# A change to a kernel

A Trainium2 kernel in raw Bass. Each change is traced through the code before it is run; then its result is given, and at the end why.

## The inputs

From the reference program:

~~~python
kernel_name = 'mk_xattn_ffn_d1_seqx_r8_f685d3'
~~~

The reference program's inputs, by name, type and shape:

~~~text
x: float32 [4, 256, 256]
ctx_512: float32 [4, 256, 64]
L0_xattn_Wq: float32 [64, 64]
L0_xattn_Wk: float32 [64, 64]
L0_xattn_gamma_raw: float32 []
L0_ffn_gate_w: float32 [8, 256]
L0_ffn_w1: float32 [8, 128, 256]
L0_ffn_w2: float32 [8, 256, 128]
L0_ffn_w3: float32 [8, 128, 256]
L0_ffn_ws1: float32 [128, 256]
L0_ffn_ws2: float32 [256, 128]
L0_ffn_ws3: float32 [128, 256]
~~~

## The kernel

This version passes the check below. Parts that the changes do not touch are left out, as marked.

~~~python
import concourse.bass as bass
from concourse import mybir
from contextlib import ExitStack
F32 = mybir.dt.float32
F32R = mybir.dt.float32r
ALU = mybir.AluOpType
ACT = mybir.ActivationFunctionType
P = 128
B = 4
LAST = B - 1
N = 256
D = 256
DC = 64
HEADS = 4
T = N // P
KD = D // P
E = 8
INTER = 128
TOPK = int(N * 0.3)
SIM_SCALE = 1.0 / (float(DC // HEADS) ** 0.5 * HEADS)
LOWEST = -3.0e38
ROUNDS = (TOPK + 7) // 8
KTH = (TOPK - 1) % 8
WINDOW = 24
AIM = TOPK - WINDOW // 2 - 1
FIRST_PIVOT = 0.6
DENSITY = 118.0
FILL = 6
SLOTS = 1 + E // 2
def experts_of(slot):
    return [0] if slot == 0 else [2 * slot - 1, 2 * slot]
def attention_ffn(nc, x, ctxT, wqkT, gamma, gateT, w1t, w3t, w2t, ws1t, ws3t, ws2t, out):
    es = ExitStack()
    with es:
        def sb(name, shape, dt=F32):
            return es.enter_context(nc.sbuf_tensor(name, shape, dt))
        def pb(name):
            return es.enter_context(nc.psum_tensor(name, [P, 512], F32))
        def sem(name):
            return es.enter_context(nc.semaphore(name))
# ... lines 41 to 46 left out
        up_raw = sb("up_raw", [P, 1 + E, 2, KD, INTER])
        up_hi = sb("up_hi", [P, 1 + E, 2, KD, INTER], F32R)
        up_lo = sb("up_lo", [P, 1 + E, 2, KD, INTER], F32R)
# ... lines 50 to 57 left out
        ones = sb("ones", [P, 1])
        above = sb("above", [P, T, WINDOW])
# ... lines 60 to 63 left out
        qkT = [sb(f"qkT_{b}", [DC, 2, N]) for b in range(B)]
        scores = [sb(f"scores_{b}", [P, T, N]) for b in range(B)]
        left = sb("left", [P, T, N])
        top8 = sb("top8", [P, T, 8])
        st0 = [sb(f"st0_{b}", [P, T, 6]) for b in range(B)]
        mv0 = [sb(f"mv0_{b}", [P, T, 2]) for b in range(B)]
# ... lines 70 to 76 left out
        pivot = [sb(f"pivot_{b}", [P, T]) for b in range(B)]
        delta = [sb(f"delta_{b}", [P, T]) for b in range(B)]
        first_delta = sb("first_delta", [P, T])
        count = sb("count", [P, T])
        over = sb("over", [P, T, N])
        near = sb("near", [P, T, WINDOW])
        place = sb("place", [P, T, WINDOW])
        hit = sb("hit", [P, 1])
        hits = sb("hits", [1, 1], mybir.dt.int32)
        kth_pick = sb("kth_pick", [P, T, WINDOW])
        kth = sb("kth", [P, T])
        sig = [sb(f"sig_{b}", [P, T, N]) for b in range(B)]
        masked = sb("masked", [P, T, N])
# ... lines 90 to 128 left out
        ps_a = pb("ps_a")
        ps_b = pb("ps_b")
        ps_h = [pb("ps_h0"), pb("ps_h1")]
        ps_u = [pb("ps_u0"), pb("ps_u1")]
        ps_c = pb("ps_c")
        ps_y = pb("ps_y")
        ps_qk = [ps_h[0], ps_h[1], ps_u[0], ps_a]
        ps_sim = [ps_b, ps_y, ps_h[0], ps_h[1]]
        ctx0_in = sem("ctx0_in")
        ctx_in = sem("ctx_in")
        x_in = [sem(f"x_in{b}") for b in range(B)]
# ... lines 140 to 143 left out
        dve_self = sem("dve_self")
# ... lines 145 to 148 left out
        above_ready = sem("above_ready")
# ... lines 150 to 153 left out
        w_hi = sem("w_hi")
        up_lo0_ready = sem("up_lo0_ready")
        dn_lo0_ready = sem("dn_lo0_ready")
        up_lo_ready = sem("up_lo_ready")
        dn_lo_ready = sem("dn_lo_ready")
        qk_ready = sem("qk_ready")
        qk_copied = sem("qk_copied")
        sim_ready = sem("sim_ready")
        sim_copied = sem("sim_copied")
        tanh_ready = sem("tanh_ready")
        sig_ready = sem("sig_ready")
        stats0_ready = sem("stats0_ready")
# ... lines 166 to 168 left out
        hit_ready = sem("hit_ready")
        hits_ready = sem("hits_ready")
        hits_taken = sem("hits_taken")
        fallback = [sem(f"fallback{b}") for b in range(B)]
# ... lines 173 to 228 left out
        def _(pool):
            done = [0]
            def link(ins):
                done[0] += 1
                ins.then_inc(pool_self, 1)
                pool.wait_ge(pool_self, done[0])
            def lower_up(s):
                a, z_ = 2 * s - 1, 2 * s + 1
                pool.wait_ge(w_hi, 2 * s + 1)
                nc.gpsimd.tensor_tensor(up_lo[:, a:z_], up_raw[:, a:z_], up_hi[:, a:z_].bitcast(F32),
                                        ALU.subtract).then_inc(up_lo_ready, 1)
            def lower_down(s):
                a, z_ = 2 * s - 1, 2 * s + 1
                pool.wait_ge(w_hi, 2 * s + 2)
                nc.gpsimd.tensor_tensor(dn_lo[:, a:z_], dn_raw[:, a:z_], dn_hi[:, a:z_].bitcast(F32),
                                        ALU.subtract).then_inc(dn_lo_ready, 1)
            def norm1(b):
                pool.wait_ge(stats1_ready, b + 1)
                link(nc.gpsimd.tensor_scalar(var1[:, :], mv1[b][:, :, 1], 1e-5, None, ALU.add))
                link(nc.gpsimd.tensor_tensor(rs1[:, :], var1[:, :], minus_half[:, :], ALU.pow))
                if b == 0:
                    pool.wait_ge(gamma_ready, 1)
                link(nc.gpsimd.tensor_scalar(c1[:, :], rs1[:, :], g_rest[:, 0:1], None, ALU.mult))
                nc.gpsimd.tensor_scalar(sc1[:, :], c1[:, :], 1.0, None, ALU.add)
                link(nc.gpsimd.tensor_tensor(mc1[:, :], mv1[b][:, :, 0], c1[:, :], ALU.mult))
                link(nc.gpsimd.tensor_scalar(bi1[:, :], mc1[:, :], -1.0, None, ALU.mult))
                for t in range(T):
                    last = nc.gpsimd.tensor_scalar(ln1[:, t, :], x_sb[:, b, t, :], sc1[:, t:t + 1],
                                                   bi1[:, t:t + 1], ALU.mult, ALU.add)
                last.then_inc(norm1_done, 1)
            def deviation0():
                pool.wait_ge(stats0_ready, 1)
                link(nc.gpsimd.tensor_tensor(dev[0][:, :], mv0[0][:, :, 1], plus_half[:, :], ALU.pow))
                nc.gpsimd.tensor_scalar(step[0][:, :], dev[0][:, :], 1.0 / DENSITY, None, ALU.mult).then_inc(pivot0_ready, 1)
            def first_pivot(b):
                pool.wait_ge(stats0_ready, b + 1)
                link(nc.gpsimd.tensor_tensor(dev[b][:, :], mv0[b][:, :, 1], plus_half[:, :], ALU.pow))
                nc.gpsimd.tensor_scalar(step[b][:, :], dev[b][:, :], 0.5 / DENSITY, None, ALU.mult)
                link(nc.gpsimd.tensor_scalar(offset[b][:, :], dev[b][:, :], -FIRST_PIVOT, None, ALU.mult))
                nc.gpsimd.tensor_tensor(neg_pivot[b][:, :], offset[b][:, :], mv0[b][:, :, 0], ALU.subtract)\
                    .then_inc(pivot0_ready, 1)
            def second_pivot(b):
                pool.wait_ge(balance_ready, b)
                link(nc.gpsimd.tensor_scalar(excess[b][:, :], balance[b][:, :], float(N - 2 * AIM), None, ALU.add))
                link(nc.gpsimd.tensor_tensor(delta[b][:, :], excess[b][:, :], step[b][:, :], ALU.mult))
                nc.gpsimd.tensor_tensor(pivot[b][:, :], delta[b][:, :], neg_pivot[b][:, :], ALU.subtract)\
                    .then_inc(pivot_ready, 1)
            def sigmoid(b):
                pool.wait_ge(tanh_ready, b + 1)
                nc.gpsimd.tensor_scalar(sig[b][:, :, :], sig[b][:, :, :], g_quarter[:, 0:1], g_quarter[:, 0:1],
                                        ALU.mult, ALU.add).then_inc(sig_ready, 1)
# ... lines 280 to 284 left out
            def norm2(b):
                pool.wait_ge(stats2_ready, b + 1)
                link(nc.gpsimd.tensor_scalar(var2[:, :], mv2[:, :, 1], 1e-5, None, ALU.add))
                nc.gpsimd.tensor_tensor(rs2[:, :], var2[:, :], minus_half[:, :], ALU.pow).then_inc(rs2_ready, 1)
            def exps(b):
                pool.wait_ge(lgd_ready, b + 1)
                nc.gpsimd.tensor_tensor(ex[:, :, :], euler[:, :, :], lgd[:, :, :], ALU.pow).then_inc(exp_ready, 1)
            def low_g(b, s):
                i = SLOTS * b + s
                w = N * len(experts_of(s))
                pool.wait_ge(ghi_ready, i + 1)
                nc.gpsimd.tensor_tensor(g_lo[i % 3][:, :w], gc[i % 2][:, :w], g_hi[i % 3][:, :w].bitcast(F32),
                                        ALU.subtract).then_inc(glo_ready, 1)
# ... lines 298 to 317 left out
            deviation0()
            norm1(0)
            sigmoid(0)
            lower_up(1)
            lower_up(2)
            lower_up(3)
            lower_down(1)
            norm2(0)
            first_pivot(1)
            sigmoid(1)
            sigmoid(2)
            second_pivot(1)
            first_pivot(2)
            lower_up(4)
            first_pivot(3)
            exps(0)
            norm1(1)
            second_pivot(2)
            low_g(0, 0)
# ... lines 337 to 369 left out
        def _(act):
            act.dma_start(wqk_sb[:, :, :], wqkT).then_inc(ctx0_in, 16)
            nc.scalar.preload_act_table(ACT.Silu)
            act.dma_start(gamma_sb[:, :], gamma.partition_broadcast(P)).then_inc(gamma_in, 16)
            act.dma_start(gate_sb[:, :, :], gateT).then_inc(gate_in, 16)
            def upper_parts(s):
                ps = experts_of(s)
                a, z_ = ps[0], ps[-1] + 1
                act.wait_ge(w_in[s], 48)
                nc.scalar.activation(up_hi[:, a:z_], up_raw[:, a:z_], ACT.Copy).then_inc(w_hi, 1)
                nc.scalar.activation(dn_hi[:, a:z_], dn_raw[:, a:z_], ACT.Copy).then_inc(w_hi, 1)
            def copy_qk(b):
                act.wait_ge(qk_ready, b + 1)
                for a in range(2):
                    nc.scalar.activation(qkT[b][:, a, :], ps_qk[b][a * DC:(a + 1) * DC, 0:N], ACT.Copy)\
                        .then_inc(qk_copied, 1)
            def copy_scores(b):
                v = ps_sim[b][:, :].rearrange("p (t n) -> p t n", t=T)
                for t in range(T):
                    act.wait_ge(sim_ready, b + 1)
                    nc.scalar.activation(scores[b][:, t, :], v[:, t, :], ACT.Copy).then_inc(sim_copied, 1)
                nc.scalar.activation(sig[b][:, :, :], v, ACT.Tanh, scale=SIM_SCALE / 2).then_inc(tanh_ready, 1)
            def balance_scores(b):
                act.wait_ge(pivot0_ready, b + 1)
                if b >= 2:
                    act.wait_ge(balance_ready, b - 1)
                for t in range(T):
                    last = nc.scalar.activation(sides[t][:, :], scores[b][:, t, :], ACT.Sign,
                                                bias=neg_pivot[b][:, t:t + 1], accum_out=balance[b][:, t:t + 1])
                last.then_inc(balance_ready, 1)
            def high_z(b):
                act.wait_ge(zT_ready, b + 1)
                if b >= 2:
                    act.wait_ge(u_ready, SLOTS * (b - 1))
                nc.scalar.activation(z_hi[b % 2][:, :, :], ps_b[:, :].rearrange("p (k n) -> p k n", k=KD),
                                     ACT.Copy).then_inc(zhi_ready, 1)
# ... lines 406 to 430 left out
            def tanh_gamma():
                act.wait_ge(gamma_in, 16)
                nc.scalar.activation(g_tanh[:, :], gamma_sb[:, :], ACT.Tanh, scale=0.5).then_inc(gamma_tanh, 1)
            def upper_gate():
                act.wait_ge(gate_in, 16)
                nc.scalar.activation(gate_r[:, :, 0, :], gate_sb[:, :, :], ACT.Copy).then_inc(gate_hi, 1)
            def round_pick():
                act.wait_ge(pick_ready, 1)
                nc.scalar.activation(pick_r[:, :, :], pick[:, :, :], ACT.Copy).then_inc(pick_rounded, 1)
            def high_last(n):
                i, cols = SLOTS * B - 1, slice(n * N, (n + 1) * N)
                act.wait_ge(gc_last, n + 1)
                act.wait_ge(down_done, i - 2)
                nc.scalar.activation(g_hi[i % 3][:, cols], gc[i % 2][:, cols], ACT.Copy).then_inc(ghi_last, 1)
            tanh_gamma()
            copy_qk(0)
            copy_scores(0)
            upper_gate()
            upper_parts(0)
            copy_qk(1)
            upper_parts(1)
            copy_qk(2)
            copy_scores(1)
            round_pick()
            upper_parts(2)
            copy_scores(2)
            upper_parts(3)
            copy_qk(3)
            copy_scores(3)
            high_z(0)
            balance_scores(1)
            upper_parts(4)
# ... lines 463 to 505 left out
        def _(dve):
            done = [0]
            near_mark = [0] * T
            def link(ins):
                done[0] += 1
                ins.then_inc(dve_self, 1)
                dve.wait_ge(dve_self, done[0])
            def stats(src, st, mv, ready):
                for t in range(T):
                    last = nc.vector.bn_stats(st[:, t, :], src[:, t, :])
# ... lines 516 to 518 left out
                last.then_inc(ready, 1)
            def norm1(b):
                dve.wait_ge(x_in[b], 16)
                stats(x_sb[:, b], st1[b], mv1[b], stats1_ready)
            def score_stats(b):
                for t in range(T):
                    dve.wait_ge(sim_copied, T * b + t + 1)
                    last = nc.vector.bn_stats(st0[b][:, t, :], scores[b][:, t, :])
                link(last)
                for t in range(T):
                    last = nc.vector.bn_aggr(mv0[b][:, t, :], st0[b][:, t, :])
                last.then_inc(stats0_ready, 1)
            def pivots0():
                dve.wait_ge(pivot0_ready, 1)
                link(nc.vector.scalar_tensor_tensor(pivot[0][:, :], dev[0][:, :], FIRST_PIVOT, mv0[0][:, :, 0],
                                                    ALU.mult, ALU.add))
                for t in range(T):
                    last = nc.vector.tensor_scalar(over[:, t, :], scores[0][:, t, :], pivot[0][:, t:t + 1], 0.0,
                                                   ALU.is_gt, ALU.add, accum_out=count[:, t:t + 1])
                link(last)
                link(nc.vector.scalar_tensor_tensor(first_delta[:, :], count[:, :], float(AIM), step[0][:, :],
                                                    ALU.subtract, ALU.mult))
                nc.vector.tensor_tensor(pivot[0][:, :], pivot[0][:, :], first_delta[:, :], ALU.add).then_inc(pivot_ready, 1)
            def drop_above(b):
                dve.wait_ge(pivot_ready, b + 1)
                for t in range(T):
                    last = nc.vector.tensor_scalar(over[:, t, :], scores[b][:, t, :], pivot[b][:, t:t + 1], 0.0,
                                                   ALU.is_gt, ALU.add, accum_out=count[:, t:t + 1])
                link(last)
                link(nc.vector.scalar_tensor_tensor(left[:, :, :], over[:, :, :], LOWEST, scores[b][:, :, :],
                                                    ALU.mult, ALU.add))
            def take_near(b, r):
                for t in range(T):
                    if r > 0:
                        dve.wait_ge(dve_self, near_mark[t])
                        nc.vector.match_replace(out=left[:, t, :], in_to_replace=near[:, t, 8 * r - 8:8 * r],
                                                in_values=left[:, t, :], imm_value=LOWEST).then_inc(dve_self, 1)
                        done[0] += 1
                        near_mark[t] = done[0]
                for t in range(T):
                    if r > 0:
                        dve.wait_ge(dve_self, near_mark[t])
                    nc.vector.max(near[:, t, 8 * r:8 * r + 8], left[:, t, :]).then_inc(dve_self, 1)
                    done[0] += 1
                    near_mark[t] = done[0]
            def pick_kth(b):
                dve.wait_ge(dve_self, near_mark[T - 1])
                dve.wait_ge(above_ready, 1)
                link(nc.vector.tensor_tensor(place[:, :, :], above[:, :, :],
                                             count[:, :].unsqueeze(2).broadcast_to([P, T, WINDOW]), ALU.is_equal))
                if b >= 1:
                    dve.wait_ge(hits_ready, b)
                nc.vector.tensor_reduce(hit[:, :], place[:, :, :], axis=mybir.AxisListType.XY, op=ALU.add)\
                    .then_inc(hit_ready, 1)
                last = nc.vector.tensor_tensor(kth_pick[:, :, :], near[:, :, :], place[:, :, :], ALU.mult)
                link(last)
                link(nc.vector.tensor_reduce(kth[:, :], kth_pick[:, :, :], axis=mybir.AxisListType.X, op=ALU.add))
            def check_hits(b):
                dve.wait_ge(hits_ready, b + 1)
                nc.vector.tensor_copy(hits[:, :], ps_c[0:1, 0:1]).then_inc(hits_taken, 1)
                dve.wait_ge(hits_taken, b + 1)
                all_hits = dve.value_load(hits[0:1, 0:1], min_val=0, max_val=N)
                with dve.If(all_hits < N):
                    n = 0
                    for r in range(ROUNDS):
                        src = scores[b] if r == 0 else left
                        for t in range(T):
                            if r > 0:
                                dve.wait_ge(fallback[b], n - 1)
                            nc.vector.max(top8[:, t, :], src[:, t, :]).then_inc(fallback[b], 1)
                            n += 1
                        if r == ROUNDS - 1:
                            break
                        for t in range(T):
                            dve.wait_ge(fallback[b], n - 1)
                            nc.vector.match_replace(out=left[:, t, :], in_to_replace=top8[:, t, :],
                                                    in_values=src[:, t, :], imm_value=LOWEST)\
                                .then_inc(fallback[b], 1)
                            n += 1
                    dve.wait_ge(fallback[b], n)
                    nc.vector.tensor_copy(kth[:, :], top8[:, :, KTH]).then_inc(fallback[b], 1)
                    dve.wait_ge(fallback[b], n + 1)
            def mask(b):
                dve.wait_ge(sig_ready, b + 1)
                for t in range(T):
                    nc.vector.scalar_tensor_tensor(masked[:, t, :], scores[b][:, t, :], kth[:, t:t + 1],
                                                   sig[b][:, t, :], ALU.is_ge, ALU.mult).then_inc(masked_ready, 1)
            def add_masked0():
                dve.wait_ge(norm1_done, 1)
                dve.wait_ge(masked_ready, T)
                nc.vector.tensor_tensor(base[:, :, :], ln1[:, :, :], masked[:, :, :], ALU.add).then_inc(base_ready, 1)
            def lower_up0():
                dve.wait_ge(w_hi, 1)
                nc.vector.tensor_tensor(up_lo[:, 0], up_raw[:, 0], up_hi[:, 0].bitcast(F32),
                                        ALU.subtract).then_inc(up_lo0_ready, 1)
            def lower_down0():
                dve.wait_ge(w_hi, 2)
                nc.vector.tensor_tensor(dn_lo[:, 0], dn_raw[:, 0], dn_hi[:, 0].bitcast(F32),
                                        ALU.subtract).then_inc(dn_lo0_ready, 1)
            def residual1(b):
                dve.wait_ge(maskT_ready, b + 1)
# ... lines 620 to 622 left out
                nc.vector.tensor_tensor(x1[b % 2][:, :, :], base[:, :, :],
                                        ps_a[:, :].rearrange("p (t n) -> p t n", t=T), ALU.add).then_inc(x1_ready, 1)
                dve.wait_ge(x1_ready, b + 1)
                stats(x1[b % 2], st2, mv2, stats2_ready)
            def norm2(b):
                dve.wait_ge(rs2_ready, b + 1)
                dve.wait_ge(stats2_ready, b + 1)
                for t in range(T):
                    nc.vector.tensor_scalar(z[:, t, :], x1[b % 2][:, t, :], mv2[:, t, 0:1], rs2[:, t:t + 1],
                                            ALU.subtract, ALU.mult).then_inc(z_ready, 1)
# ... lines 633 to 636 left out
            def route_a(b):
                if b == 0:
                    dve.wait_ge(consts_ready, 1)
                dve.wait_ge(logits_ready, b + 1)
                link(nc.vector.tensor_copy(lgp[:, :, :, :],
                                           ps_a[:, 0:T * 2 * E].rearrange("p (t a e) -> p t a e", t=T, a=2)))
                link(nc.vector.tensor_tensor(lgx[:, :, 0:E], lgp[:, :, 0, :], lgp[:, :, 1, :], ALU.add))
                for t in range(T):
                    last = nc.vector.max(lg8[:, t, :], lgx[:, t, 0:E])
                link(last)
                nc.vector.tensor_copy(take[:, :, 0:2], lg8[:, :, 0:2]).then_inc(dve_self, 1)
                done[0] += 1
                if b >= 1:
                    dve.wait_ge(exp_ready, b)
                nc.vector.tensor_tensor(lgd[:, :, :], lgx[:, :, 0:E], lg8[:, :, 0:1].broadcast_to([P, T, E]),
                                        ALU.subtract).then_inc(lgd_ready, 1)
                dve.wait_ge(dve_self, done[0])
                for t in range(T):
                    last = nc.vector.match_replace(out=rest[:, t, :], in_to_replace=take[:, t, :],
                                                   in_values=lgx[:, t, :], imm_value=LOWEST)
                link(last)
                link(nc.vector.tensor_tensor(chosen[:, :, :], lgx[:, :, 0:E], rest[:, :, 0:E], ALU.not_equal))
            def route_b(b):
                dve.wait_ge(exp_ready, b + 1)
                nc.vector.tensor_reduce(exs[:, :], ex[:, :, :], axis=mybir.AxisListType.X, op=ALU.add)\
                    .then_inc(dve_self, 1)
                done[0] += 1
                nc.vector.tensor_tensor(exc[:, :, :], ex[:, :, :], chosen[:, :, :], ALU.mult)
                dve.wait_ge(dve_self, done[0])
                link(nc.vector.reciprocal(exr[:, :], exs[:, :]))
                link(nc.vector.tensor_tensor(comb[:, :, :], exc[:, :, :],
                                             exr[:, :].unsqueeze(2).broadcast_to([P, T, E]), ALU.mult))
                link(nc.vector.tensor_copy(comb_r[:, :, 0, :], comb[:, :, :]))
                nc.vector.tensor_tensor(comb_r[:, :, 1, :], comb[:, :, :], comb_r[:, :, 0, :].bitcast(F32),
                                        ALU.subtract).then_inc(comb_ready, 1)
            def gate_values(b, s):
                i = SLOTS * b + s
                w = N * len(experts_of(s))
                dve.wait_ge(silu_ready, i + 1)
                dve.wait_ge(u_ready, i + 1)
                if s == 0:
                    if i >= 2:
                        dve.wait_ge(glo_ready, i - 1)
                    nc.vector.tensor_tensor(gc[i % 2][:, :w], sil[i % 2][:, :w], ps_u[i % 2][:, :w],
                                            ALU.mult).then_inc(prod_ready, 1)
                else:
                    if 4 * b + s > 2:
                        dve.wait_ge(gc_ready, 4 * b + max(s - 2, 0))
                    nc.vector.tensor_tensor(prod[i % 2][:, :w], sil[i % 2][:, :w], ps_u[i % 2][:, :w],
                                            ALU.mult).then_inc(prod_ready, 1)
            def weigh_values(b, s):
                i = SLOTS * b + s
                if i >= 2:
                    dve.wait_ge(glo_ready, i - 1)
                dve.wait_ge(prod_ready, i + 1)
                dve.wait_ge(spread_ready, 4 * b + s)
                nc.vector.tensor_tensor(gc[i % 2][:, :], prod[i % 2][:, :], ps_c[:, :], ALU.mult).then_inc(gc_ready, 1)
# ... lines 694 to 706 left out
            def residual2(b):
                dve.wait_ge(down_done, SLOTS * (b + 1))
                nc.vector.tensor_tensor(fin[b][:, :, :], x1[b % 2][:, :, :],
                                        ps_y[:, :].rearrange("p (t d) -> p t d", t=T), ALU.add).then_inc(fin_ready, 1)
            def gamma_parts():
                dve.wait_ge(gamma_tanh, 1)
                nc.vector.tensor_scalar(g_rest[:, :], g_tanh[:, :], -0.5, 0.5, ALU.mult, ALU.add)
                nc.vector.tensor_scalar(g_quarter[:, :], g_tanh[:, :], 0.125, 0.125, ALU.mult, ALU.add)\
                    .then_inc(gamma_ready, 1)
            def lower_gate():
                dve.wait_ge(gate_hi, 1)
                nc.vector.tensor_tensor(gate_r[:, :, 1, :], gate_sb[:, :, :], gate_r[:, :, 0, :].bitcast(F32),
                                        ALU.subtract).then_inc(gate_ready, 1)
            gamma_parts()
            norm1(0)
            norm1(1)
            score_stats(0)
            lower_up0()
            pivots0()
            drop_above(0)
            take_near(0, 0)
            take_near(0, 1)
            take_near(0, 2)
            pick_kth(0)
            check_hits(0)
            mask(0)
            lower_gate()
            add_masked0()
# ... lines 735 to 742 left out
            route_a(0)
            gate_values(0, 0)
            take_near(1, 0)
            take_near(1, 1)
            gate_values(0, 1)
            take_near(1, 2)
            route_b(0)
            pick_kth(1)
            gate_values(0, 2)
            check_hits(1)
            mask(1)
            weigh_values(0, 1)
            weigh_values(0, 2)
            residual1(1)
# ... lines 757 to 764 left out
            gate_values(1, 0)
            for b in range(1, LAST):
                take_near(b + 1, 0)
                take_near(b + 1, 1)
                route_a(b)
                take_near(b + 1, 2)
                gate_values(b, 1)
                pick_kth(b + 1)
                route_b(b)
                check_hits(b + 1)
                mask(b + 1)
                residual2(b - 1)
                gate_values(b, 2)
                weigh_values(b, 1)
# ... lines 779 to 807 left out
        def _(pe):
            def keep_warm(n):
                pe.wait_ge(ident_ready, 2)
                for _ in range(n):
                    nc.tensor.matmul(ps_u[1][:, 0:P], ident[:, :], ident[:, :], start=True, stop=True)
            def project(b):
                if b == 0:
                    pe.wait_ge(ctx0_in, 32)
                else:
                    pe.wait_ge(ctx_in, 16)
                nc.tensor.matmul(ps_qk[b][:, 0:N], wqk_sb[:, :, :].rearrange("p a c -> p (a c)"),
                                 ctx_sb[:, b * N:(b + 1) * N], start=True, stop=True).then_inc(qk_ready, 1)
            def similar(b):
                pe.wait_ge(qk_copied, 2 * b + 2)
                for t in range(T):
                    last = nc.tensor.matmul(ps_sim[b][:, t * N:(t + 1) * N], qkT[b][:, 0, t * P:(t + 1) * P],
                                            qkT[b][:, 1, :], start=True, stop=True)
                last.then_inc(sim_ready, 1)
            def sum_hits(b):
                if b >= 2:
                    pe.wait_ge(gc_ready, 4 * (b - 1))
                pe.wait_ge(ident_ready, 2)
                pe.wait_ge(above_ready, 1)
                pe.wait_ge(hit_ready, b + 1)
                nc.tensor.matmul(ps_c[0:1, 0:1], ones[:, :], hit[:, :], start=True, stop=True).then_inc(hits_ready, 1)
            def transpose_masked(b):
                if b == 0:
                    pe.wait_ge(qk_copied, 2 * B)
                for t in range(T):
                    pe.wait_ge(masked_ready, T * b + t + 1)
                    for j in range(T):
                        last = nc.tensor.transpose(ps_a[:, j * N + t * P:j * N + (t + 1) * P],
                                                   masked[:, t, j * P:(j + 1) * P], ident[:, :])
                last.then_inc(maskT_ready, 1)
            def transpose_z(b):
                if b == 0:
                    pe.wait_ge(tanh_ready, 1)
                else:
                    pe.wait_ge(zlo_ready, b)
                for t in range(T):
                    pe.wait_ge(z_ready, T * b + t + 1)
                    for k in range(KD):
                        last = nc.tensor.transpose(ps_b[:, k * N + t * P:k * N + (t + 1) * P],
                                                   z[:, t, k * P:(k + 1) * P], ident[:, :])
                last.then_inc(zT_ready, 1)
            def logits(b):
                pe.wait_ge(zhi_ready, b + 1)
                if b == 0:
                    pe.wait_ge(gate_ready, 1)
                pe.wait_ge(zlo_ready, b + 1)
                pe.wait_ge(x1_ready, b + 1)
                n = 0
                for zz in (z_hi, z_lo):
                    for k in range(KD):
                        last = nc.tensor.matmul(ps_a[0:2 * E, 0:N], gate_r[:, k, :, :].rearrange("p a e -> p (a e)"),
                                                zz[b % 2][:, k, :], start=(n == 0), stop=(n == 2 * KD - 1))
                        n += 1
                last.then_inc(lgT_ready, 1)
            def transpose_logits(b):
                pe.wait_ge(lgT_copied, b + 1)
                for t in range(T):
                    last = nc.tensor.transpose(ps_a[:, t * 2 * E:(t + 1) * 2 * E], lgT[:, t * P:(t + 1) * P],
                                               ident[0:2 * E, 0:2 * E])
                last.then_inc(logits_ready, 1)
# ... lines 872 to 878 left out
            def up(b, s):
                i = SLOTS * b + s
                if s == 0:
                    pe.wait_ge(zhi_ready, b + 1)
                if i < 2:
                    pe.wait_ge(tanh_ready, i + 3)
                if b == 0:
                    pe.wait_ge(w_hi, 2 * s + 2)
                    if s == 0:
                        pe.wait_ge(up_lo0_ready, 1)
                    else:
                        pe.wait_ge(up_lo_ready, s)
                if i >= 2:
                    pe.wait_ge(silu_ready, i - 1)
                    pe.wait_ge(prod_ready, i - 1)
                for a, (bank, ready) in enumerate(((ps_h, h_ready), (ps_u, u_ready))):
                    for n, e in enumerate(experts_of(s)):
                        dst = bank[i % 2][:, n * N:(n + 1) * N]
                        m = 0
                        for w, zz in ((up_hi, z_hi), (up_lo, z_hi), (up_hi, z_lo)):
                            if zz is z_lo:
                                pe.wait_ge(zlo_ready, b + 1)
                            for k in range(KD):
                                last = nc.tensor.matmul(dst, w[:, e, a, k, :], zz[b % 2][:, k, :],
                                                        start=(m == 0), stop=(m == 3 * KD - 1))
                                m += 1
                    last.then_inc(ready, 1)
# ... lines 906 to 925 left out
            def down(b, s):
                i = SLOTS * b + s
                if s == 0 and b >= 1:
                    pe.wait_ge(fin_ready, b)
                if b == 0 and s == 0:
                    pe.wait_ge(tanh_ready, 2)
                    pe.wait_ge(dn_lo0_ready, 1)
                elif b == 0:
                    pe.wait_ge(dn_lo_ready, s)
                pe.wait_ge(ghi_ready, i + 1)
                pe.wait_ge(glo_ready, i + 1)
                for n, e in enumerate(experts_of(s)):
                    last = down_expert(i, s, n, e)
                last.then_inc(down_done, 1)
# ... lines 940 to 944 left out
                last.then_inc(down_done, 1)
            keep_warm(5)
            project(0)
            keep_warm(2)
            keep_warm(1)
            similar(0)
            project(1)
            project(2)
            keep_warm(2)
            project(3)
            similar(1)
            keep_warm(3)
            similar(2)
            keep_warm(2)
            keep_warm(2)
            keep_warm(7)
            sum_hits(0)
            keep_warm(3)
            transpose_masked(0)
            keep_warm(7)
            similar(3)
            transpose_z(0)
            keep_warm(2)
            logits(0)
            up(0, 0)
            transpose_logits(0)
            keep_warm(5)
            up(0, 1)
            up(0, 2)
            up(0, 3)
            sum_hits(1)
            transpose_comb(0)
            spread(0, 1)
            down(0, 0)
# ... lines 979 to 984 left out
            for b in range(1, LAST):
                spread(b - 1, 4)
                down(b - 1, 2)
                up(b, 0)
                logits(b)
                up(b, 1)
                transpose_logits(b)
                down(b - 1, 3)
                up(b, 2)
                down(b - 1, 4)
                sum_hits(b + 1)
                transpose_comb(b)
                up(b, 3)
                spread(b, 1)
# ... lines 999 to 1026 left out
def kernel(**inputs):
# ... lines 1028 to 1049 left out
    args = [nc.dram_tensor(k, v.shape, mybir.dt.from_np(v.dtype), kind="ExternalInput").ap()
            for k, v in arrays.items()]
    args.append(nc.dram_tensor("out_x", (B, N, D), F32, kind="ExternalOutput").ap())
# ... lines 1053 to 1056 left out
~~~

## The check

Each version is built for the chip and then run in the instruction-level simulator with its race detector on. The run must end, and the outputs must be finite and agree with the reference within bounds. A version can fail by a data race, a semaphore race, a deadlock, NaN or inf, wrong values, a read of memory that it has not written, or a refusal by the build. The simulator fills memory that was never written with NaN and refuses most reads of bytes that still belong to an earlier tile.

## Change 1, to the kernel above

~~~diff
--- before.py
+++ after.py
@@ -80,7 +80,8 @@
         count = sb("count", [P, T])
         over = sb("over", [P, T, N])
         near = sb("near", [P, T, WINDOW])
-        place = sb("place", [P, T, WINDOW])
+        not_over = sb("not_over", [P, T])
+        in_window = sb("in_window", [P, T])
         hit = sb("hit", [P, 1])
         hits = sb("hits", [1, 1], mybir.dt.int32)
         kth_pick = sb("kth_pick", [P, T, WINDOW])
@@ -133,7 +134,10 @@
         ps_c = pb("ps_c")
         ps_y = pb("ps_y")
         ps_qk = [ps_h[0], ps_h[1], ps_u[0], ps_a]
-        ps_sim = [ps_b, ps_y, ps_h[0], ps_h[1]]
+        ps_first = [ps_c, ps_y]
+        ps_sim = [None, ps_b, ps_h[0], ps_h[1]]
+        def hits_at(b):
+            return (ps_a if b == 0 else ps_c)[0:1, 0:1]
         ctx0_in = sem("ctx0_in")
         ctx_in = sem("ctx_in")
         x_in = [sem(f"x_in{b}") for b in range(B)]
@@ -158,6 +162,10 @@
         dn_lo_ready = sem("dn_lo_ready")
         qk_ready = sem("qk_ready")
         qk_copied = sem("qk_copied")
+        k0_copied = sem("k0_copied")
+        first_sim = sem("first_sim")
+        first_stats = sem("first_stats")
+        count_ready = sem("count_ready")
         sim_ready = sem("sim_ready")
         sim_copied = sem("sim_copied")
         tanh_ready = sem("tanh_ready")
@@ -242,6 +250,10 @@
                 pool.wait_ge(w_hi, 2 * s + 2)
                 nc.gpsimd.tensor_tensor(dn_lo[:, a:z_], dn_raw[:, a:z_], dn_hi[:, a:z_].bitcast(F32),
                                         ALU.subtract).then_inc(dn_lo_ready, 1)
+            def lower_up0():
+                pool.wait_ge(w_hi, 1)
+                nc.gpsimd.tensor_tensor(up_lo[:, 0], up_raw[:, 0], up_hi[:, 0].bitcast(F32),
+                                        ALU.subtract).then_inc(up_lo0_ready, 1)
             def norm1(b):
                 pool.wait_ge(stats1_ready, b + 1)
                 link(nc.gpsimd.tensor_scalar(var1[:, :], mv1[b][:, :, 1], 1e-5, None, ALU.add))
@@ -318,19 +330,20 @@
             deviation0()
             norm1(0)
             sigmoid(0)
+            lower_up0()
             lower_up(1)
-            lower_up(2)
-            lower_up(3)
-            lower_down(1)
             norm2(0)
             first_pivot(1)
+            lower_up(2)
+            second_pivot(1)
             sigmoid(1)
+            lower_up(3)
+            first_pivot(2)
+            lower_down(1)
+            exps(0)
+            lower_up(4)
             sigmoid(2)
-            second_pivot(1)
-            first_pivot(2)
-            lower_up(4)
             first_pivot(3)
-            exps(0)
             norm1(1)
             second_pivot(2)
             low_g(0, 0)
@@ -378,6 +391,14 @@
                 act.wait_ge(w_in[s], 48)
                 nc.scalar.activation(up_hi[:, a:z_], up_raw[:, a:z_], ACT.Copy).then_inc(w_hi, 1)
                 nc.scalar.activation(dn_hi[:, a:z_], dn_raw[:, a:z_], ACT.Copy).then_inc(w_hi, 1)
+            def copy_q0():
+                act.wait_ge(qk_ready, 1)
+                nc.scalar.activation(qkT[0][:, 0, :], ps_qk[0][0:DC, 0:N], ACT.Copy).then_inc(qk_copied, 1)
+            def tanh_first():
+                for t in range(T):
+                    act.wait_ge(first_stats, t + 1)
+                    last = nc.scalar.activation(sig[0][:, t, :], ps_first[t][:, 0:N], ACT.Tanh, scale=SIM_SCALE / 2)
+                last.then_inc(tanh_ready, 1)
             def copy_qk(b):
                 act.wait_ge(qk_ready, b + 1)
                 for a in range(2):
@@ -386,7 +407,7 @@
             def copy_scores(b):
                 v = ps_sim[b][:, :].rearrange("p (t n) -> p t n", t=T)
                 for t in range(T):
-                    act.wait_ge(sim_ready, b + 1)
+                    act.wait_ge(sim_ready, b)
                     nc.scalar.activation(scores[b][:, t, :], v[:, t, :], ACT.Copy).then_inc(sim_copied, 1)
                 nc.scalar.activation(sig[b][:, :, :], v, ACT.Tanh, scale=SIM_SCALE / 2).then_inc(tanh_ready, 1)
             def balance_scores(b):
@@ -442,21 +463,21 @@
                 act.wait_ge(gc_last, n + 1)
                 act.wait_ge(down_done, i - 2)
                 nc.scalar.activation(g_hi[i % 3][:, cols], gc[i % 2][:, cols], ACT.Copy).then_inc(ghi_last, 1)
+            copy_q0()
+            tanh_first()
             tanh_gamma()
-            copy_qk(0)
-            copy_scores(0)
+            copy_qk(1)
+            copy_qk(2)
+            upper_parts(0)
+            copy_qk(3)
+            copy_scores(1)
+            upper_parts(1)
             upper_gate()
-            upper_parts(0)
-            copy_qk(1)
-            upper_parts(1)
-            copy_qk(2)
-            copy_scores(1)
+            copy_scores(2)
+            upper_parts(2)
+            copy_scores(3)
             round_pick()
-            upper_parts(2)
-            copy_scores(2)
             upper_parts(3)
-            copy_qk(3)
-            copy_scores(3)
             high_z(0)
             balance_scores(1)
             upper_parts(4)
@@ -520,9 +541,20 @@
             def norm1(b):
                 dve.wait_ge(x_in[b], 16)
                 stats(x_sb[:, b], st1[b], mv1[b], stats1_ready)
+            def copy_k0():
+                dve.wait_ge(qk_ready, 1)
+                nc.vector.tensor_copy(qkT[0][:, 1, :], ps_qk[0][DC:2 * DC, 0:N]).then_inc(k0_copied, 1)
+            def first_score_stats():
+                for t in range(T):
+                    dve.wait_ge(first_sim, t + 1)
+                    nc.vector.bn_stats(st0[0][:, t, :], ps_first[t][:, 0:N]).then_inc(first_stats, 1)
+                dve.wait_ge(first_stats, T)
+                for t in range(T):
+                    last = nc.vector.bn_aggr(mv0[0][:, t, :], st0[0][:, t, :])
+                last.then_inc(stats0_ready, 1)
             def score_stats(b):
                 for t in range(T):
-                    dve.wait_ge(sim_copied, T * b + t + 1)
+                    dve.wait_ge(sim_copied, T * (b - 1) + t + 1)
                     last = nc.vector.bn_stats(st0[b][:, t, :], scores[b][:, t, :])
                 link(last)
                 for t in range(T):
@@ -532,21 +564,37 @@
                 dve.wait_ge(pivot0_ready, 1)
                 link(nc.vector.scalar_tensor_tensor(pivot[0][:, :], dev[0][:, :], FIRST_PIVOT, mv0[0][:, :, 0],
                                                     ALU.mult, ALU.add))
-                for t in range(T):
-                    last = nc.vector.tensor_scalar(over[:, t, :], scores[0][:, t, :], pivot[0][:, t:t + 1], 0.0,
+                dve.wait_ge(tanh_ready, 1)
+                for t in range(T):
+                    last = nc.vector.tensor_scalar(over[:, t, :], ps_first[t][:, 0:N], pivot[0][:, t:t + 1], 0.0,
                                                    ALU.is_gt, ALU.add, accum_out=count[:, t:t + 1])
                 link(last)
                 link(nc.vector.scalar_tensor_tensor(first_delta[:, :], count[:, :], float(AIM), step[0][:, :],
                                                     ALU.subtract, ALU.mult))
                 nc.vector.tensor_tensor(pivot[0][:, :], pivot[0][:, :], first_delta[:, :], ALU.add).then_inc(pivot_ready, 1)
+            def scores_of(b, t):
+                return ps_first[t][:, 0:N] if b == 0 else scores[b][:, t, :]
             def drop_above(b):
                 dve.wait_ge(pivot_ready, b + 1)
                 for t in range(T):
-                    last = nc.vector.tensor_scalar(over[:, t, :], scores[b][:, t, :], pivot[b][:, t:t + 1], 0.0,
-                                                   ALU.is_gt, ALU.add, accum_out=count[:, t:t + 1])
-                link(last)
-                link(nc.vector.scalar_tensor_tensor(left[:, :, :], over[:, :, :], LOWEST, scores[b][:, :, :],
-                                                    ALU.mult, ALU.add))
+                    nc.vector.tensor_scalar(over[:, t, :], scores_of(b, t), pivot[b][:, t:t + 1], 0.0,
+                                            ALU.is_gt, ALU.add, accum_out=count[:, t:t + 1]).then_inc(count_ready, 1)
+                dve.wait_ge(count_ready, T * (b + 1))
+                nc.vector.tensor_scalar(not_over[:, :], count[:, :], float(TOPK - 1), None, ALU.is_le)                    .then_inc(dve_self, 1)
+                done[0] += 1
+                mid_mark = done[0]
+                for t in range(T):
+                    nc.vector.scalar_tensor_tensor(left[:, t, :], over[:, t, :], LOWEST, scores_of(b, t),
+                                                   ALU.mult, ALU.add).then_inc(dve_self, 1)
+                    done[0] += 1
+                    near_mark[t] = done[0]
+                    if t == 0:
+                        dve.wait_ge(dve_self, mid_mark)
+                        if b >= 1:
+                            dve.wait_ge(hits_ready, b)
+                        nc.vector.scalar_tensor_tensor(in_window[:, :], count[:, :], float(TOPK - WINDOW),
+                                                       not_over[:, :], ALU.is_ge, ALU.mult,
+                                                       accum_out=hit[:, :]).then_inc(hit_ready, 1)
             def take_near(b, r):
                 for t in range(T):
                     if r > 0:
@@ -556,61 +604,58 @@
                         done[0] += 1
                         near_mark[t] = done[0]
                 for t in range(T):
-                    if r > 0:
-                        dve.wait_ge(dve_self, near_mark[t])
+                    dve.wait_ge(dve_self, near_mark[t])
                     nc.vector.max(near[:, t, 8 * r:8 * r + 8], left[:, t, :]).then_inc(dve_self, 1)
                     done[0] += 1
                     near_mark[t] = done[0]
             def pick_kth(b):
-                dve.wait_ge(dve_self, near_mark[T - 1])
-                dve.wait_ge(above_ready, 1)
-                link(nc.vector.tensor_tensor(place[:, :, :], above[:, :, :],
-                                             count[:, :].unsqueeze(2).broadcast_to([P, T, WINDOW]), ALU.is_equal))
-                if b >= 1:
-                    dve.wait_ge(hits_ready, b)
-                nc.vector.tensor_reduce(hit[:, :], place[:, :, :], axis=mybir.AxisListType.XY, op=ALU.add)\
-                    .then_inc(hit_ready, 1)
-                last = nc.vector.tensor_tensor(kth_pick[:, :, :], near[:, :, :], place[:, :, :], ALU.mult)
+                if b == 0:
+                    dve.wait_ge(above_ready, 1)
+                for t in range(T):
+                    dve.wait_ge(dve_self, near_mark[t])
+                    last = nc.vector.scalar_tensor_tensor(kth_pick[:, t, :], above[:, t, :], count[:, t:t + 1],
+                                                          near[:, t, :], ALU.is_equal, ALU.mult,
+                                                          accum_out=kth[:, t:t + 1])
                 link(last)
-                link(nc.vector.tensor_reduce(kth[:, :], kth_pick[:, :, :], axis=mybir.AxisListType.X, op=ALU.add))
+            def read_hits(b):
+                dve.wait_ge(hits_ready, b + 1)
+                nc.vector.tensor_copy(hits[:, :], hits_at(b)).then_inc(hits_taken, 1)
             def check_hits(b):
-                dve.wait_ge(hits_ready, b + 1)
-                nc.vector.tensor_copy(hits[:, :], ps_c[0:1, 0:1]).then_inc(hits_taken, 1)
                 dve.wait_ge(hits_taken, b + 1)
                 all_hits = dve.value_load(hits[0:1, 0:1], min_val=0, max_val=N)
                 with dve.If(all_hits < N):
                     n = 0
-                    for r in range(ROUNDS):
-                        src = scores[b] if r == 0 else left
+                    for t in range(T):
+                        dve.wait_ge(dve_self, near_mark[t])
+                        nc.vector.tensor_copy(left[:, t, :], scores_of(b, t)).then_inc(fallback[b], 1)
+                        n += 1
+                    for r in range(ROUNDS - 1):
                         for t in range(T):
-                            if r > 0:
-                                dve.wait_ge(fallback[b], n - 1)
-                            nc.vector.max(top8[:, t, :], src[:, t, :]).then_inc(fallback[b], 1)
+                            dve.wait_ge(fallback[b], n - 1)
+                            nc.vector.max(top8[:, t, :], left[:, t, :]).then_inc(fallback[b], 1)
                             n += 1
-                        if r == ROUNDS - 1:
-                            break
                         for t in range(T):
                             dve.wait_ge(fallback[b], n - 1)
                             nc.vector.match_replace(out=left[:, t, :], in_to_replace=top8[:, t, :],
-                                                    in_values=src[:, t, :], imm_value=LOWEST)\
+                                                    in_values=left[:, t, :], imm_value=LOWEST)\
                                 .then_inc(fallback[b], 1)
                             n += 1
+                    nc.vector.memset(count[:, :], float(8 * (ROUNDS - 1))).then_inc(fallback[b], 1)
+                    n += 1
                     dve.wait_ge(fallback[b], n)
-                    nc.vector.tensor_copy(kth[:, :], top8[:, :, KTH]).then_inc(fallback[b], 1)
-                    dve.wait_ge(fallback[b], n + 1)
+                    for t in range(T):
+                        nc.vector.max(near[:, t, 0:8], left[:, t, :]).then_inc(fallback[b], 1)
+                        n += 1
+                    dve.wait_ge(fallback[b], n)
             def mask(b):
                 dve.wait_ge(sig_ready, b + 1)
                 for t in range(T):
-                    nc.vector.scalar_tensor_tensor(masked[:, t, :], scores[b][:, t, :], kth[:, t:t + 1],
+                    nc.vector.scalar_tensor_tensor(masked[:, t, :], scores_of(b, t), kth[:, t:t + 1],
                                                    sig[b][:, t, :], ALU.is_ge, ALU.mult).then_inc(masked_ready, 1)
             def add_masked0():
                 dve.wait_ge(norm1_done, 1)
                 dve.wait_ge(masked_ready, T)
                 nc.vector.tensor_tensor(base[:, :, :], ln1[:, :, :], masked[:, :, :], ALU.add).then_inc(base_ready, 1)
-            def lower_up0():
-                dve.wait_ge(w_hi, 1)
-                nc.vector.tensor_tensor(up_lo[:, 0], up_raw[:, 0], up_hi[:, 0].bitcast(F32),
-                                        ALU.subtract).then_inc(up_lo0_ready, 1)
             def lower_down0():
                 dve.wait_ge(w_hi, 2)
                 nc.vector.tensor_tensor(dn_lo[:, 0], dn_raw[:, 0], dn_hi[:, 0].bitcast(F32),
@@ -717,18 +762,19 @@
                 dve.wait_ge(gate_hi, 1)
                 nc.vector.tensor_tensor(gate_r[:, :, 1, :], gate_sb[:, :, :], gate_r[:, :, 0, :].bitcast(F32),
                                         ALU.subtract).then_inc(gate_ready, 1)
+            copy_k0()
+            first_score_stats()
+            norm1(0)
             gamma_parts()
-            norm1(0)
-            norm1(1)
-            score_stats(0)
-            lower_up0()
             pivots0()
             drop_above(0)
             take_near(0, 0)
+            read_hits(0)
+            norm1(1)
+            check_hits(0)
             take_near(0, 1)
             take_near(0, 2)
             pick_kth(0)
-            check_hits(0)
             mask(0)
             lower_gate()
             add_masked0()
@@ -747,9 +793,10 @@
             gate_values(0, 1)
             take_near(1, 2)
             route_b(0)
-            pick_kth(1)
+            read_hits(1)
             gate_values(0, 2)
             check_hits(1)
+            pick_kth(1)
             mask(1)
             weigh_values(0, 1)
             weigh_values(0, 2)
@@ -769,9 +816,10 @@
                 route_a(b)
                 take_near(b + 1, 2)
                 gate_values(b, 1)
-                pick_kth(b + 1)
+                read_hits(b + 1)
                 route_b(b)
                 check_hits(b + 1)
+                pick_kth(b + 1)
                 mask(b + 1)
                 residual2(b - 1)
                 gate_values(b, 2)
@@ -817,22 +865,30 @@
                     pe.wait_ge(ctx_in, 16)
                 nc.tensor.matmul(ps_qk[b][:, 0:N], wqk_sb[:, :, :].rearrange("p a c -> p (a c)"),
                                  ctx_sb[:, b * N:(b + 1) * N], start=True, stop=True).then_inc(qk_ready, 1)
+            def similar0():
+                pe.wait_ge(qk_copied, 1)
+                pe.wait_ge(k0_copied, 1)
+                for t in range(T):
+                    nc.tensor.matmul(ps_first[t][:, 0:N], qkT[0][:, 0, t * P:(t + 1) * P], qkT[0][:, 1, :],
+                                     start=True, stop=True).then_inc(first_sim, 1)
             def similar(b):
-                pe.wait_ge(qk_copied, 2 * b + 2)
+                pe.wait_ge(qk_copied, 2 * b + 1)
                 for t in range(T):
                     last = nc.tensor.matmul(ps_sim[b][:, t * N:(t + 1) * N], qkT[b][:, 0, t * P:(t + 1) * P],
                                             qkT[b][:, 1, :], start=True, stop=True)
                 last.then_inc(sim_ready, 1)
             def sum_hits(b):
+                if b == 0:
+                    pe.wait_ge(qk_copied, 2 * B - 1)
                 if b >= 2:
                     pe.wait_ge(gc_ready, 4 * (b - 1))
                 pe.wait_ge(ident_ready, 2)
                 pe.wait_ge(above_ready, 1)
                 pe.wait_ge(hit_ready, b + 1)
-                nc.tensor.matmul(ps_c[0:1, 0:1], ones[:, :], hit[:, :], start=True, stop=True).then_inc(hits_ready, 1)
+                nc.tensor.matmul(hits_at(b), ones[:, :], hit[:, :], start=True, stop=True).then_inc(hits_ready, 1)
             def transpose_masked(b):
                 if b == 0:
-                    pe.wait_ge(qk_copied, 2 * B)
+                    pe.wait_ge(hits_taken, 1)
                 for t in range(T):
                     pe.wait_ge(masked_ready, T * b + t + 1)
                     for j in range(T):
@@ -841,7 +897,7 @@
                 last.then_inc(maskT_ready, 1)
             def transpose_z(b):
                 if b == 0:
-                    pe.wait_ge(tanh_ready, 1)
+                    pe.wait_ge(tanh_ready, 2)
                 else:
                     pe.wait_ge(zlo_ready, b)
                 for t in range(T):
@@ -945,34 +1001,29 @@
                 last.then_inc(down_done, 1)
             keep_warm(5)
             project(0)
-            keep_warm(2)
             keep_warm(1)
-            similar(0)
+            similar0()
             project(1)
             project(2)
-            keep_warm(2)
             project(3)
             similar(1)
             keep_warm(3)
             similar(2)
-            keep_warm(2)
-            keep_warm(2)
-            keep_warm(7)
             sum_hits(0)
-            keep_warm(3)
+            similar(3)
+            keep_warm(18)
             transpose_masked(0)
-            keep_warm(7)
-            similar(3)
+            keep_warm(10)
             transpose_z(0)
             keep_warm(2)
+            up(0, 0)
             logits(0)
-            up(0, 0)
             transpose_logits(0)
             keep_warm(5)
             up(0, 1)
             up(0, 2)
+            sum_hits(1)
             up(0, 3)
-            sum_hits(1)
             transpose_comb(0)
             spread(0, 1)
             down(0, 0)
@@ -988,11 +1039,11 @@
                 up(b, 0)
                 logits(b)
                 up(b, 1)
+                sum_hits(b + 1)
                 transpose_logits(b)
                 down(b - 1, 3)
                 up(b, 2)
                 down(b - 1, 4)
-                sum_hits(b + 1)
                 transpose_comb(b)
                 up(b, 3)
                 spread(b, 1)
~~~

### Trace

1. The diff, hunk by hunk.
 - SBUF: `place` goes; `not_over` and `in_window`, both [P, T], arrive.
 - PSUM: `ps_first = [ps_c, ps_y]` holds batch 0's scores, `ps_sim[1]` becomes `ps_b`, and `hits_at(0)` is in `ps_a`, later ones in `ps_c`.
 - Semaphores: `k0_copied`, `first_sim`, `first_stats`, `count_ready` are added.
 - Pool: gains `lower_up0`; `second_pivot(1)` and `exps(0)` move up, `first_pivot(3)`, `lower_up(4)` and `sigmoid(2)` fall after `exps(0)`.
 - ACT: `copy_q0` and `tanh_first` replace batch 0's copies; `sim_ready` thresholds drop by one; call order changes.
 - DVE: `copy_k0`, `first_score_stats`, PSUM reads through `scores_of`, a new `drop_above`, `pick_kth`, `read_hits` and fallback.
 - PE: `similar0`, new thresholds, `sum_hits` and `up(0, 0)` earlier, different `keep_warm` counts.

2. Space. `place` took 2*24*4 = 192 bytes per partition; the two new tiles are 8 data bytes each before padding. No growth worth a sum. No PSUM tile is added.

3. Do the `qk_copied` thresholds fit? `copy_q0` gives 1, `copy_qk(1)` 2 and 3, `copy_qk(2)` 4 and 5, `copy_qk(3)` 6 and 7. `similar(b)` waits for 2b+1: 3, 5, 7. `sum_hits(0)` waits for 2B-1 = 7. `sim_ready` gives 1, 2, 3 for b = 1, 2, 3, and `act.wait_ge(sim_ready, b)` matches. `score_stats(b)` waits for T*(b-1)+t+1: 1, 2 for b = 1, and 5, 6 for b = 3, of six increments. All fit.

4. Bank `ps_h0` at the start: ACT reads partitions 0:64 and DVE reads 64:128. The Trainium skill's PSUM page puts collisions at bank × 32-partition quadrant, so these are apart. DVE writes `qkT[0][:, 1, :]`, ACT the other half. `similar0` waits on both, which also frees `ps_h0` for `similar(2)`.

5. Batch 0's banks `ps_c` and `ps_y`. `bn_stats` t waits `first_sim` t+1; Tanh t waits `first_stats` t+1. While ACT reads `ps_c`, DVE may read `ps_y`: different banks. Could DVE return to `ps_c` while ACT reads? `pivots0` has `dve.wait_ge(tanh_ready, 1)` before its first score read, and the increment sits on the last Tanh. Closed, and it covers every later DVE read.

6. Who overwrites them? `sum_hits(1)` writes `ps_c` after `hit_ready` 2, from `drop_above(1)`, which follows `mask(0)` and `add_masked0`'s `dve.wait_ge(masked_ready, T)`. `down(0, 0)` writes `ps_y`; PE has already waited for `masked_ready` 2 in `transpose_masked(0)`, and DVE's last `ps_y` read is that mask. ACT's read is covered by `tanh_ready` 2.

7. `ps_b`: `similar(1)` writes it, ACT copies and Tanhs it, raising `tanh_ready` to 2; `transpose_z(0)` now waits for 2. `up(0, 0)` on `ps_h0` waits for 3, which is batch 2's Tanh; `up(0, 1)` on `ps_h1` waits for 4, batch 3's. Right banks.

8. `ps_a`: `project(3)` is read by `copy_qk(3)`, closed by 7 in `sum_hits(0)`. DVE's `read_hits(0)` increments `hits_taken`; `transpose_masked(0)` waits for 1. Closed.

9. `drop_above`. `count_ready` is 2 after batch 0, 4 after 1, 8 after 3; the wait is T*(b+1). `pivots0` adds none to it. Then `not_over` takes increment k+1, `left` t=0 k+2, and `in_window` waits for k+1; `left` t=1 takes k+3. `done` counts three and three are attached, all on one in-order engine. Is `hit` overwritten too soon? `hits_ready` >= b says PE has read the former value. `not_over`'s former reader is `in_window(b-1)`, whose result PE consumed before `read_hits(b-1)` passed.

10. Values. TOPK = 76. The window is 52 <= count <= 75, i.e. j = 75-count in 0..23, the same cases `place` could match. Two ones per partition over 128 partitions give 256 = N. Does `accum_out` of `scalar_tensor_tensor` sum, or fold with `mult`? The Trainium skill does not say which; a sum is what makes both `hit` and `kth` right, and nothing printed contradicts it. This stays a residual doubt.

11. Operand legality: each `scalar_tensor_tensor` has at most one PSUM tensor input (`scores_of(0, t)` beside `over` or `sig`). SBUF pairs all start at partition 0. No Pool or DMA instruction gained a PSUM operand.

12. Fallback. ROUNDS = 10. Two copies make n = 2. `max` t=0 waits for 1, t=1 for 2; `match_replace` t=0 waits for 3, which is `max` t=0; the next round's `max` t=0 waits for 5, its match. After nine rounds n = 38, memset makes 39 and is waited for, then two maxes. 72 values are removed, count = 72, j = 3 = KTH. For batch 0 the block runs before `take_near(0, 1)`; near[0:8] stays put, so the pick still finds index 3. The opening copies wait for `near_mark[t]`, closing the hazard on `left`.

13. `take_near` and `pick_kth`. With r = 0 the max waits for `near_mark[t]`, set by `left` t. `pick_kth` waits for the last max of each t, and the closing `link` guards `kth` before `mask`.

14. Deadlock at PE's `sum_hits(0)` before `similar(3)`: it needs `hit_ready` 1. DVE reaches it with waits that include `tanh_ready` 1, `pivot0_ready` 1 and its own marks, none needing `similar(3)`. ACT's `copy_qk(3)` precedes any wait on `sim_ready`. No cycle.

15. Pool's `second_pivot(1)` needs `balance_ready` 1, after ACT's `high_z(0)`, after `transpose_z(0)`, after DVE's `norm2(0)`; Pool's `norm2(0)` and `first_pivot(1)` precede it. `lower_up0` precedes too, so `up(0, 0)` can run. `exps(0)` waits for `route_a(0)`, whose needs lie earlier. `first_pivot(3)` now follows it; whether ACT's `balance_scores(3)` comes before `copy_logits(0)` is in left-out lines and is not guessed at.

16. The loop's `sum_hits(b + 1)` before `transpose_logits(b)`: at b = 1 it needs `gc_ready` 4 and `hit_ready` 3. `gate_values(1, 1)` waits for `gc_ready` 4 on DVE itself, with only `route_a(1)`, `take_near` calls printed ahead in the iteration, so `weigh_values(0, 4)` precedes `route_a(1)`. `drop_above(2)` must precede `take_near(2, 0)`. Neither needs `transpose_logits(1)`. Between the new and old place PE writes no `ps_c` in printed lines; `spread` bodies are left out, but the calls keep their order against `sum_hits` as before. `read_hits(b + 1)` before `route_b(b)` needs only that matmul.

17. Weighing: no printed fault. The riskiest new access is the DVE read of `ps_c` and `ps_y` beside ACT's Tanh, closed by `dve.wait_ge(tanh_ready, 1)`. Doubts left are the accumulator's fold and the left-out call order. The forecast is a pass.

Verdict before the run: it passes the check (chance of passing: 82 in 100).

### Result

The version passed the check. It also gave the right result on a Trainium2 chip.

## Why change 1 passed

A near version deadlocked:

~~~text
DeadlockException: Deadlock detected!
simulate(): machine quiescent with 55 timeline(s) still parked — deadlock:
  core 0 I-1654: parked on SemWait { wait: SyncWait { sync_type: semaphore, id: 173, ant_name: Some("prod_ready"), wait_mode: sem_ge_imm, wait_value: Some(2), wait_reg: None }, receive_overhead_ns: 29 }
  core 0 I-1674: parked on Devic
~~~

From that version to this one:

~~~diff
--- before.py
+++ after.py
@@ -790,11 +790,11 @@
             gate_values(0, 0)
             take_near(1, 0)
+            take_near(1, 1)
+            gate_values(0, 1)
+            take_near(1, 2)
+            route_b(0)
             read_hits(1)
-            gate_values(0, 1)
+            gate_values(0, 2)
             check_hits(1)
-            take_near(1, 1)
-            route_b(0)
-            take_near(1, 2)
-            gate_values(0, 2)
             pick_kth(1)
             mask(1)
@@ -813,12 +813,12 @@
             for b in range(1, LAST):
                 take_near(b + 1, 0)
+                take_near(b + 1, 1)
+                route_a(b)
+                take_near(b + 1, 2)
+                gate_values(b, 1)
                 read_hits(b + 1)
-                route_a(b)
+                route_b(b)
                 check_hits(b + 1)
-                take_near(b + 1, 1)
-                gate_values(b, 1)
-                take_near(b + 1, 2)
                 pick_kth(b + 1)
-                route_b(b)
                 mask(b + 1)
                 residual2(b - 1)
@@ -1023,6 +1023,6 @@
             up(0, 1)
             up(0, 2)
+            sum_hits(1)
             up(0, 3)
-            sum_hits(1)
             transpose_comb(0)
             spread(0, 1)
@@ -1040,9 +1040,9 @@
                 logits(b)
                 up(b, 1)
+                sum_hits(b + 1)
                 transpose_logits(b)
                 down(b - 1, 3)
                 up(b, 2)
                 down(b - 1, 4)
-                sum_hits(b + 1)
                 transpose_comb(b)
                 up(b, 3)
~~~

The easiest place to break is the ring between PE and DVE through `sum_hits(1)`, `read_hits(1)`, `prod_ready` and `up(0, 3)`. `read_hits(1)` waits for `hits_ready` 2, which only `sum_hits(1)` raises. `up(0, 3)` has i = 3 and waits for `prod_ready` i - 1 = 2, raised by `gate_values(0, 1)`.

In the near version DVE calls `read_hits(1)` before `gate_values(0, 1)`, and PE calls `up(0, 3)` before `sum_hits(1)`. PE parks at `prod_ready` 2 and DVE at `hits_ready` 2. The message prints the park of I-1654 on `prod_ready` with value 2. That this is `up(0, 3)` is read from the code, and the DVE park is likely one of the other 54 timelines.

Here `gate_values(0, 1)` stands before `read_hits(1)`, and `sum_hits(1)` stands after `up(0, 2)`, which asks only for `prod_ready` 1, and before `up(0, 3)`. By the code either order alone cuts this ring; neither half was run alone. `sum_hits(1)` also needs `hit_ready` 2, from `drop_above(1)`, whose call is left out but has to precede `take_near(1, 0)`. The rule is the code's: two engines' waits must not each need an increment that stands behind the other's wait.

The trace in hindsight. The forecast was right. Steps 5 to 8 close the shared banks and step 14 closes the first `sum_hits(0)` ring. The ring that the near version fell into was not traced: no step follows `prod_ready` or places `sum_hits(1)` against `up(0, 3)` and `gate_values(0, 1)`. Step 16 treats only the loop's move. Step 10 left the fold of `accum_out` open; the passing run, with `kth` built on it, supports the sum. Step 15 left `balance_scores(3)` against `copy_logits(0)` open, and step 16 inferred the places of `weigh_values(0, 4)` and `drop_above(2)` from left-out lines; the run shows that no deadlock arose from them.

To carry over. When a blocking read on one engine is moved across calls that feed another engine, list both queues and check that the producer of its semaphore does not stand behind a wait, such as `prod_ready` 2, that only a call after the read can raise.
